# A change to a kernel

A Trainium2 kernel in raw Bass. Each change is traced through the code before it is run; then its result is given, and at the end why.

## The inputs

From the reference program:

~~~python
kernel_name = 'mk_adaln_d1_jaxref_r4_5ee368'
~~~

The reference program's inputs, by name, type and shape:

~~~text
L0_attn_x: float32 [4, 512, 512]
L0_attn_wq: float32 [512, 3072]
L0_attn_wkv_a: float32 [512, 192]
L0_attn_wkv_b: float32 [128, 4096]
L0_attn_wo: float32 [2048, 512]
L0_ffn_wa: float32 [512, 16]
L0_ffn_rg: float32 [16, 512, 256]
L0_ffn_rgb: float32 [16, 256]
L0_ffn_rw1: float32 [16, 512, 256]
L0_ffn_rb1: float32 [16, 256]
L0_ffn_rw2: float32 [16, 256, 512]
L0_ffn_rb2: float32 [16, 512]
L0_ffn_sg: float32 [2, 512, 256]
L0_ffn_sgb: float32 [2, 256]
L0_ffn_sw1: float32 [2, 512, 256]
L0_ffn_sb1: float32 [2, 256]
L0_ffn_sw2: float32 [2, 256, 512]
L0_ffn_sb2: float32 [2, 512]
L0_c: float32 [4, 512]
L0_wmod: float32 [512, 3072]
~~~

## The kernel

This version passes the check below. Parts that the changes do not touch are left out, as marked.

~~~python
from contextlib import ExitStack
import numpy as np
import concourse.bass as bass
from concourse import mybir
ALU = mybir.AluOpType
ACT = mybir.ActivationFunctionType
AX = mybir.AxisListType
F32 = mybir.dt.float32
F32R = mybir.dt.float32r
BF16 = mybir.dt.bfloat16
I32 = mybir.dt.int32
U32 = mybir.dt.uint32
B, S, D = 4, 512, 512
H, NOPE, ROPE, VD, LORA = 16, 128, 64, 128, 128
E, SH, F = 16, 2, 256
P = 128
DC = D // P
FC = F // P
TB = S // P
NT = B * TB
QD = NOPE + ROPE
KVD = NOPE + VD
SCALE = 1.0 / float(np.sqrt(NOPE + ROPE))
EPS = 1e-5
HALF = ROPE // 2
TOP = 2
PB = 2 * P
NBLK = (B * S * TOP) // PB + E
VECS = 6
class Chain:
    def __init__(self, eng, sem, base=0):
        self.eng, self.sem, self.base, self.n = eng, sem, base, 0
    def after(self, ins):
        ins.then_inc(self.sem, 1)
        self.wait()
    def wait(self):
        self.n += 1
        self.eng.wait_ge(self.sem, self.base + self.n)
class Kernel:
    def __init__(self, nc, ctx, ins, out):
        self.nc, self.ctx, self.out = nc, ctx, out
        self.ins = ins
# ... lines 43 to 46 left out
        self.hT_d = d("hT_d", [B, P, DC, 2, S], F32)
        self.cT_d = d("cT_d", [B, P, 2, S], F32)
        self.kpe_d = d("kpe_d", [B, P, 2, S], F32)
        self.c_d = d("c_d", [B, P, TB, 2, P], F32)
        self.qpe_d = d("qpe_d", [B, H, P, S], F32)
# ... lines 52 to 55 left out
        self.ident = self.sb("ident", [P, P], F32)
        self.identb = self.sb("identb", [P, P], BF16)
        self.maskb = self.sb("maskb", [P, P], BF16)
    def sb(self, name, shape, dt, ctx=None):
        return (ctx or self.ctx).enter_context(self.nc.sbuf_tensor(name, shape, dt))
    def ps(self, name, shape, dt, ctx):
        return ctx.enter_context(self.nc.psum_tensor(name, shape, dt))
    def sem(self, name):
        self.sems.append(self.nc.alloc_semaphore(name=name))
        return self.sems[-1]
# ... lines 66 to 70 left out
def split3(nc, out, pairs):
    last = None
    for n, (sh, sl, mh, ml) in enumerate(pairs):
        nc.tensor.matmul(out, sh, mh, start=n == 0, stop=False)
        nc.tensor.matmul(out, sh, ml, start=False, stop=False)
        last = nc.tensor.matmul(out, sl, mh, start=False, stop=n == len(pairs) - 1)
    return last
def stage_weights(K, Mhl, modcol):
    nc = K.nc
    with ExitStack() as ctx:
        sb = lambda n, s, d: K.sb(n, s, d, ctx)
# ... lines 82 to 94 left out
        pq = K.ps("w_pq", [P, 2, D], F32, ctx)
        pk = K.ps("w_pk", [P, 2, D], F32, ctx)
# ... lines 97 to 101 left out
        mod_mm, mod_ev, dch = K.sem("w_mod_mm"), K.sem("w_mod_ev"), K.sem("w_dch")
        mod_ok, col_t, col_ok, mod_out = K.sem("w_mod_ok"), K.sem("w_col_t"), K.sem("w_col_ok"), K.sem("w_mod_out")
        in_s = [K.sem("w_in0"), K.sem("w_in1")]
        out_s = [K.sem("w_out0"), K.sem("w_out1")]
        tr, ev_q, ev_k, mm = K.sem("w_tr"), K.sem("w_ev_q"), K.sem("w_ev_k"), K.sem("w_mm")
        hi_w, lo_w = K.sem("w_hi"), K.sem("w_lo")
        with nc.Block() as block:
# ... lines 109 to 159 left out
            def _(dve):
# ... lines 161 to 168 left out
                for v in range(VECS):
                    dve.wait_ge(mod_mm, v + 1)
                    nc.vector.tensor_copy(mrow[:, v], pm[0:B, v % 2]).then_inc(mod_ev, 1)
                dve.wait_ge(mod_ev, VECS)
                ch = Chain(dve, dch)
                for v in (1, 4):
                    nc.vector.tensor_scalar(mrow[:, v], mrow[:, v], 1.0, None, ALU.add).then_inc(mod_ev, 1)
# ... lines 176 to 182 left out
                nc.vector.tensor_scalar(msgn[:, 0], msgn[:, 0], 1.0, None, ALU.mult).then_inc(mod_ok, 1)
# ... lines 184 to 186 left out
                with dve.Fori(0, H // 2) as j:
                    for u in range(2):
                        h = j * 2 + u
                        dve.wait_ge(tr, h + 1)
                        nc.vector.tensor_copy(kvT[:, u], pk[:, u, 0:KVD]).then_inc(ev_k, 1)
                        dve.wait_ge(hi_w, h * 2 + 1)
                        nc.vector.tensor_tensor(hl[:, u, 1], pw[:, u], hl[:, u, 0].bitcast(F32),
                                                ALU.subtract).then_inc(lo_w, 1)
                        dve.wait_ge(hi_w, h * 2 + 2)
                        nc.vector.tensor_tensor(Mhl[:, bass.ds(h, 1), 1, :].rearrange("p a n -> p (a n)"), pm[:, u],
                                                Mhl[:, bass.ds(h, 1), 0, :].rearrange("p a n -> p (a n)").bitcast(F32),
                                                ALU.subtract).then_inc(lo_w, 1)
            @block.tensor
            def _(pe):
# ... lines 201 to 220 left out
                with pe.Fori(0, H // 2) as j:
                    for u in range(2):
                        h = j * 2 + u
                        pe.wait_ge(in_s[u], j * 48 + 48)
                        for c in range(DC):
                            nc.tensor.transpose(pq[:, u, c * P:(c + 1) * P], wq[:, u, c], K.ident[:, :])
                        for n in range(2):
                            t = nc.tensor.transpose(pk[:, u, n * P:(n + 1) * P], wkv[:, u, n * P:(n + 1) * P], K.ident[:, :])
# ... lines 229 to 232 left out
                        pe.wait_ge(ev_k, h + 1)
                        for c in range(DC):
                            nc.tensor.matmul(pw[:, u, c * P:(c + 1) * P], wqT[:, u, c * P:(c + 1) * P],
                                             kvT[:, u, 0:P], start=True, stop=True)
                        nc.tensor.matmul(pm[:, u], kvT[:, u, P:2 * P], wo[:, u], start=True, stop=True).then_inc(mm, 1)
                    pe.wait_ge(lo_w, j * 4 + 4)
def stage_project(K, modcol):
# ... lines 240 to 452 stand in the diff
    OFF = {0: 0, 3: 5 * P, 1: 6 * P, 2: 9 * P}
    ZERO = 4 * P
    NPT = 11 * P
    with ExitStack() as ctx:
        sb = lambda n, s, d: K.sb(n, s, d, ctx)
        hT = sb("a_hT", [P, 2, DC, 2, S], F32R)
        cT = sb("a_cT", [P, 2, 2, S], F32R)
        kpe = sb("a_kpe", [P, 2, 2, S], F32R)
        cv = sb("a_cv", [P, TB, 2, P], F32R)
        wqk = sb("a_wqk", [P, 2, 2, DC, P], F32R)
        qpe = sb("a_qpe", [P, 2, S], F32R)
        qT = sb("a_qT", [P, 2, S], F32R)
        pr = sb("a_pr", [P, TB, S], F32)
        pT = sb("a_pT", [P, 2, NPT], F32R)
        oT = sb("a_oT", [P, 2, 2, S], F32R)
        acc = sb("a_acc", [P, TB, D], F32)
        nmax = sb("a_nmax", [P, TB], F32)
        rsum = sb("a_rsum", [P, TB], F32)
        rinv = sb("a_rinv", [P, TB], F32)
# ... lines 472 to 478 left out
        w_in = [K.sem("a_w_in0"), K.sem("a_w_in1")]
        q_in = [K.sem("a_q_in0"), K.sem("a_q_in1")]
        qp, q_hi, q_lo = K.sem("a_qp"), K.sem("a_q_hi"), K.sem("a_q_lo")
        sc, mx, ex, rc, nr = K.sem("a_sc"), K.sem("a_mx"), K.sem("a_ex"), K.sem("a_rc"), K.sem("a_nr")
        pt, p_hi, p_lo = K.sem("a_pt"), K.sem("a_p_hi"), K.sem("a_p_lo")
# ... lines 484 to 489 left out
        with nc.Block() as block:
            @block.sync
            def _(sp):
                def load_w(g, u):
                    sp.dma_start(wqk[:, u].rearrange("p s c n -> p (s c n)").bitcast(F32),
                                 K.wqk_d[bass.ds(g % H, 1)].rearrange("a p s c n -> p (a s c n)")).then_inc(w_in[u], 16)
# ... lines 496 to 501 left out
                with sp.Fori(0, B * PAIRS - 1) as n:
                    for u in range(2):
                        g = n * 2 + u
                        sp.wait_ge(qp, g + 1)
# ... lines 506 to 509 left out
            def _(pool):
                def load(b):
                    s = b % 2
                    pool.dma_start(hT[:, s].rearrange("p c s n -> p (c s n)").bitcast(F32),
                                   K.hT_d[b].rearrange("p c s n -> p (c s n)")).then_inc(b_in[s], 16)
                    pool.dma_start(cT[:, s].rearrange("p s n -> p (s n)").bitcast(F32),
                                   K.cT_d[b].rearrange("p s n -> p (s n)")).then_inc(b_in[s], 16)
                    pool.dma_start(kpe[:, s].rearrange("p s n -> p (s n)").bitcast(F32),
                                   K.kpe_d[b].rearrange("p s n -> p (s n)")).then_inc(b_in[s], 16)
# ... lines 519 to 536 left out
            def _(act):
# ... lines 538 to 544 left out
                def q_high(g):
                    act.wait_ge(qp, g + 1)
                    nc.scalar.activation(qT[:, 0], psX[:, :], ACT.Copy, scale=SCALE).then_inc(q_hi, 1)
# ... lines 548 to 577 left out
            def _(dve):
# ... lines 579 to 593 left out
                def q_low(g):
                    dve.wait_ge(q_hi, g + 1)
                    nc.vector.scalar_tensor_tensor(out=qT[:, 1], in0=psX[:, :], scalar=SCALE, in1=qT[:, 0].bitcast(F32),
                                                   op0=ALU.mult, op1=ALU.subtract).then_inc(q_lo, 1)
# ... lines 598 to 604 left out
                def add_out(b, n, t, first):
                    dve.wait_ge(ot, n * 4 + t + 2)
                    part = acc[:, t]
# ... lines 608 to 721 left out
def stage_shared(K, M):
    nc = K.nc
    with ExitStack() as ctx:
        sb = lambda n, s, d: K.sb(n, s, d, ctx)
# ... lines 726 to 732 left out
        half = sb("s_half", [P, 1], F32)
# ... lines 734 to 737 left out
        st = sb("s_st", [P, 2, 6], F32)
        mv = sb("s_mv", [P, 2, 4], F32)
        hf = sb("s_hf", [P, 2, D], F32)
        hT = sb("s_hT", [P, 2, 2, D], F32R)
# ... lines 742 to 745 left out
        px = K.ps("s_px", [P, D], F32, ctx)
        pg = K.ps("s_pg", [P, 2, 2 * F], F32, ctx)
        py = K.ps("s_py", [P, 2, 512], F32, ctx)
        po = K.ps("s_po", [P, 2, D], F32, ctx)
        pl = K.ps("s_pl", [P, 512], F32, ctx)
        w_in, w_hi, w_lo, c_in = K.sem("s_w_in"), K.sem("s_w_hi"), K.sem("s_w_lo"), K.sem("s_c_in")
        x_in = [K.sem("s_x_in0"), K.sem("s_x_in1")]
        h_out = [K.sem("s_h_out0"), K.sem("s_h_out1")]
        step_v, step_p = K.sem("s_step_v"), K.sem("s_step_p")
        dch, pch, b2_ok = K.sem("s_dch"), K.sem("s_pch"), K.sem("s_b2_ok")
        var_ok, rstd, xn, x_used = K.sem("s_var_ok"), K.sem("s_rstd"), K.sem("s_xn"), K.sem("s_x_used")
        h2_ok, tr, h_hi, h_lo = K.sem("s_h2_ok"), K.sem("s_tr"), K.sem("s_h_hi"), K.sem("s_h_lo")
# ... lines 758 to 784 left out
                def tiles(j, more):
                    for u in range(2):
                        t = j * 2 + u
                        if more:
                            sp.wait_ge(x_used, t + 1)
                            load(t + 2, u)
                        sp.wait_ge(h2_ok, t + 1)
                        sp.dma_start(K.h2_d[bass.ds(t * P, P), :], h2[:, u]).then_inc(h_out[u], 16)
# ... lines 793 to 825 left out
                def tiles(j, more):
                    for u in range(2):
                        t = j * 2 + u
                        if more or not u:
                            scale((t + 1) // TB, t + 1, 1 - u)
                        base(j // 2, t, u)
# ... lines 832 to 841 left out
                def h_high(t, u):
                    act.wait_ge(tr, t + 1)
                    nc.scalar.activation(hf[:, u], px[:, :], ACT.Copy)
                    nc.scalar.activation(hT[:, u, 0], px[:, :], ACT.Copy).then_inc(h_hi, 1)
# ... lines 846 to 854 left out
                def tiles(j, more):
                    for u in range(2):
                        t = j * 2 + u
                        gelu(t, 0)
                        gelu(t, 1)
                        y_high(t, 0)
                        if more or not u:
                            h_high(t + 1, 1 - u)
                        y_high(t, 1)
                        if more or not u:
                            logits(t + 1)
# ... lines 866 to 899 left out
                def h_low(t, u):
                    dve.wait_ge(h_hi, t + 1)
                    nc.vector.tensor_tensor(hT[:, u, 1], px[:, :], hT[:, u, 0].bitcast(F32), ALU.subtract).then_inc(h_lo, 1)
# ... lines 903 to 967 left out
                def tiles(j, more):
                    for u in range(2):
                        t = j * 2 + u
                        first(t, u, 0)
                        first(t, u, 1)
                        y_trans(t, 0)
                        if more or not u:
                            transposes(t + 1, 1 - u)
                        second(t, u, 0)
                        y_trans(t, 1)
                        if more or not u:
                            router(t + 1, 1 - u)
                        second(t, u, 1)
# ... lines 981 to 991 left out
        sb = lambda n, s, d: K.sb(n, s, d, ctx)
        small = sb("r_small", [P, NS], F32)
        tok = sb("r_tok", [P, NT], I32)
# ... lines 995 to 1003 left out
        nb, first, base = sb("r_nb", [P, E], F32), sb("r_first", [P, E], F32), sb("r_base", [P, E], F32)
# ... lines 1005 to 1010 left out
        dch, sig, mb_ok, ranks, zero = K.sem("r_dch"), K.sem("r_sig"), K.sem("r_mb_ok"), K.sem("r_ranks"), K.sem("r_zero")
        pos_ok = K.sem("r_pos_ok")
        rev = small[:, 0:E]
        before = small[:, E:E + E * E].rearrange("p (e f) -> p e f", f=E)
# ... lines 1015 to 1096 left out
def stage_routed(K, M):
# ... lines 1098 to 1101 left out
    NF = 2 * FC
    with ExitStack() as ctx:
        sb = lambda n, s, d: K.sb(n, s, d, ctx)
# ... lines 1105 to 1113 left out
        bias = sb("e_bias", [P, 2, NF], F32)
# ... lines 1115 to 1120 left out
        px = K.ps("e_px", [P, DC, PB], F32, ctx)
# ... lines 1122 to 1126 left out
        w1_in, w2_in, b_in, x_in, y_out = two("e_w1_in"), two("e_w2_in"), two("e_b_in"), two("e_x_in"), two("e_y_out")
# ... lines 1128 to 1134 left out
        def run(eng, head, body, tail):
            head()
            body(0, True, LB)
            with eng.Fori(1, LB - 2) as j:
                body(j, False, LB)
            body(LB - 2, False, 1)
            body(LB - 1, False, 0)
            tail()
        with nc.Block() as block:
# ... lines 1144 to 1179 left out
                def body(j, first, left):
                    for u in range(2):
                        k = j * 2 + u
                        if left * 2 - u >= 2:
                            sp.wait_ge(w1_lo, k + 2)
                            sp.wait_ge(w1_lop, k + 2)
                            load1(k + 3, 1 - u)
                        if left:
                            sp.wait_ge(w2_lo, k + 1)
                            load2(k + 2, u)
                        if not first:
                            store(k - 2, u)
                        if left:
                            sp.wait_ge(y_ok, k * 2 + 2)
                            load_bias(k + 2, u)
# ... lines 1195 to 1201 left out
            def _(pool):
# ... lines 1203 to 1219 left out
                def body(j, first, left):
                    for u in range(2):
                        k = j * 2 + u
                        if left or not u:
                            w1_low(k + 1, 1 - u)
                        if left * 2 - u >= 2:
                            gather(k + 3, 1 - u)
                run(pool, head, body, lambda: None)
            @block.scalar
            def _(act):
# ... lines 1230 to 1260 left out
                def body(j, first, left):
                    for u in range(2):
                        k = j * 2 + u
                        if u or not first:
                            y_high(k - 1, 1 - u)
                        if left or not u:
                            w1_high(k + 1, j + u, 1 - u, u or not first)
                        w2_high(k, j, u, first)
                        if not first:
                            rows(k - 2, j - 1, u)
                        gelu(k, j, u, first)
                        if left or not u:
                            x_high(k + 1, 1 - u)
# ... lines 1274 to 1279 left out
            def _(dve):
# ... lines 1281 to 1323 left out
                def body(j, first, left):
# ... lines 1325 to 1344 left out
            def _(pe):
                def x_trans(k, j, u):
                    pe.wait_ge(x_in[u], j * 16 * PT + 16 * PT)
                    for c in range(DC):
                        for i in range(PT):
                            m = nc.tensor.transpose(px[:, c, i * P:(i + 1) * P], xg[:, u, i, c * P:(c + 1) * P], K.ident[:, :])
                    m.then_inc(tr, 1)
# ... lines 1352 to 1382 left out
                def body(j, first, left):
                    for u in range(2):
                        k = j * 2 + u
                        first_(k, u)
                        if left or not u:
                            x_trans(k + 1, j + u, 1 - u)
                        if u or not first:
                            second(k - 1, 1 - u, first)
                run(pe, head, body, lambda: second(NBLK - 1, 1, False))
def stage_combine(K, M):
    nc = K.nc
    with ExitStack() as ctx:
        sb = lambda n, s, d: K.sb(n, s, d, ctx)
# ... lines 1396 to 1401 left out
        pc = K.ps("f_pc", [E, 2, 512], F32, ctx)
        pb = K.ps("f_pb", [P, 2, D], F32, ctx)
        step_p = K.sem("f_step_p")
        at_ok, dch, o_ok, b2_in = K.sem("f_at_ok"), K.sem("f_dch"), K.sem("f_o_ok"), K.sem("f_b2_in")
        ct, ct_ok, bb = K.sem("f_ct"), K.sem("f_ct_ok"), K.sem("f_bb")
        r_in = [K.sem("f_r_in0"), K.sem("f_r_in1")]
        o_out = [K.sem("f_o_out0"), K.sem("f_o_out1")]
        with nc.Block() as block:
# ... lines 1410 to 1438 left out
            def _(pe):
                pe.wait_ge(b2_in, 16)
                with pe.Fori(0, NT // 2) as j:
                    for u in range(2):
                        t = j * 2 + u
                        pe.wait_ge(at_ok, t * 2 + 2)
                        nc.tensor.transpose(pc[:, u, 0:P], cm[:, u], K.ident[:, :]).then_inc(ct, 1)
# ... lines 1446 to 1448 left out
            def _(dve):
                def places(t, u):
                    nc.vector.tensor_copy(at[:, u], M.pos[:, :, bass.ds(t, 1)].rearrange("p k a -> p (k a)")).then_inc(at_ok, 1)
                    nc.vector.tensor_copy(cm[:, u], M.cmb[:, bass.ds(t, 1)].rearrange("p a e -> p (a e)")).then_inc(at_ok, 1)
                def tiles(j, more):
                    for u in range(2):
# ... lines 1455 to 1466 left out
                        nc.vector.tensor_tensor(o[:, u], r[:, u, 0], M.base[:, bass.ds(t, 1)].rearrange("p a n -> p (a n)"),
                                                ALU.add).then_inc(o_ok, 1)
# ... lines 1469 to 1471 left out
                for u in range(2):
                    dve.sem_inc(o_out[u], 16)
# ... lines 1474 to 1481 left out
        self.base = K.sb("base", [P, NT, D], F32, ctx)
# ... lines 1483 to 1487 left out
def program(nc, ins, out):
    with ExitStack() as ctx:
        K = Kernel(nc, ctx, ins, out)
        with ExitStack() as att:
            Mhl = K.sb("Mhl", [P, H, 2, D], F32R, att)
            modcol = K.sb("modcol", [P, B, 2, DC], F32, att)
            stage_weights(K, Mhl, modcol)
            stage_project(K, modcol)
# ... lines 1496 to 1500 left out
            stage_route(K, M)
            stage_routed(K, M)
            stage_combine(K, M)
_INS = ["L0_attn_x", "L0_attn_wq", "L0_attn_wkv_a", "L0_attn_wkv_b", "L0_attn_wo", "L0_ffn_wa", "L0_ffn_rg",
        "L0_ffn_rgb", "L0_ffn_rw1", "L0_ffn_rb1", "L0_ffn_rw2", "L0_ffn_rb2", "L0_ffn_sg", "L0_ffn_sgb",
        "L0_ffn_sw1", "L0_ffn_sb1", "L0_ffn_sw2", "L0_ffn_sb2", "L0_c", "L0_wmod"]
def constants():
# ... lines 1508 to 1514 stand in the diff
    small = np.concatenate([E - np.arange(E), (f < e).ravel(), np.arange(NBLK)]).astype(np.float32)[None, :]
    tok = (np.arange(P)[:, None] + P * np.arange(NT)[None, :]).astype(np.int32)
    return {"c_rope": rope, "c_const": const, "c_small": small, "c_tok": tok}
def kernel(**inputs):
    import concourse.bacc as _bacc
    from concourse.bass_utils import run_bass_kernel_spmd as _run
    nc = _bacc.Bacc("TRN2", target_bir_lowering=False, num_devices=1)
    arrays, ins = {}, {}
    for name, a in [(n, inputs[n]) for n in _INS] + list(constants().items()):
        a = np.ascontiguousarray(a)
        arrays[f"in_{name}"] = a
        ins[name] = nc.dram_tensor(f"in_{name}", a.shape, mybir.dt.from_np(a.dtype), kind="ExternalInput").ap()
    out = nc.dram_tensor("out_0", (B, S, D), F32, kind="ExternalOutput").ap()
    program(nc, ins, out)
    r = _run(nc, [arrays], core_ids=[0])
    return r.results[0]["out_0"]
~~~

## The check

Each version is built for the chip and then run in the instruction-level simulator with its race detector on. The run must end, and the outputs must be finite and agree with the reference within bounds. A version can fail by a data race, a semaphore race, a deadlock, NaN or inf, wrong values, a read of memory that it has not written, or a refusal by the build. The simulator fills memory that was never written with NaN and refuses most reads of bytes that still belong to an earlier tile.

## Change 1, to the kernel above

~~~diff
--- before.py
+++ after.py
@@ -240,213 +240,297 @@
     nc = K.nc
     NQ = H * ROPE
     NC = LORA + ROPE
+    GH = P // HALF
+    NG = H // GH
+    assert NG == TB == DC == 4 and ROPE + ROPE == P
     with ExitStack() as ctx:
         sb = lambda n, s, d: K.sb(n, s, d, ctx)
-        wst = sb("p_wst", [P, DC, NQ], F32)
-        wpe = sb("p_wpe", [P, DC, 2, NQ], F32R)
+        wpe = sb("p_wpe", [P, DC, 2, NG, 2, P], F32R)
         wcst = sb("p_wcst", [P, DC, NC], F32)
-        wc = sb("p_wc", [P, DC, 2, NC], F32R)
-        rope = sb("p_rope", [P, TB, ROPE], F32)
-        half = sb("p_half", [P, 1], F32)
-        x = sb("p_x", [P, 2, D], F32)
-        st = sb("p_st", [P, 2, 6], F32)
-        mv = sb("p_mv", [P, 2, 4], F32)
-        hf = sb("p_hf", [P, 2, DC, P], F32)
-        hT = sb("p_hT", [P, 2, DC, 2, P], F32R)
-        cf = sb("p_cf", [P, 2, P], F32)
-        chl = sb("p_chl", [P, 2, 2, P], F32R)
-        qk = sb("p_qk", [P, 2, H + 1, ROPE], F32)
-        rt = sb("p_rt", [P, 2, 4, H + 1, HALF], F32)
-        qr = sb("p_qr", [P, 2, H + 1, ROPE], F32)
-        qs = sb("p_qs", [P, 2, H, P], F32R)
-        ck = sb("p_ck", [P, 2, 2, 2, P], F32R)
-        px = K.ps("p_px", [P, 2, DC * P], F32, ctx)
-        pc = K.ps("p_pc", [P, 512], F32, ctx)
-        pq = K.ps("p_pq", [P, NQ], F32, ctx)
-        pt = K.ps("p_pt", [P, 2, 4 * P], F32, ctx)
-        pk = K.ps("p_pk", [P, 512], F32, ctx)
-        w_in, w_hi, w_lo = K.sem("p_w_in"), K.sem("p_w_hi"), K.sem("p_w_lo")
-        x_in = [K.sem("p_x_in0"), K.sem("p_x_in1")]
-        pch, dch = K.sem("p_pch"), K.sem("p_dch")
-        step_v, step_e = K.sem("p_step_v"), K.sem("p_step_e")
+        wc = sb("p_wc", [P, DC, 2, 2 * P], F32R)
+        tab = sb("p_tab", [P, 4, S], F32)
+        x = sb("p_x", [P, TB, D], F32)
+        st = sb("p_st", [P, TB, 6], F32)
+        mv = sb("p_mv", [P, TB, 2], F32)
+        ve = sb("p_ve", [P, TB], F32)
+        rs = sb("p_rs", [P, TB], F32)
+        half = sb("p_half", [P, TB], F32)
+        mc = sb("p_mc", [P, 2, 2, DC], F32)
+        hf = sb("p_hf", [P, 2, S], F32)
+        hT = sb("p_hT", [P, 2, DC, 2, S], F32R)
+        cf = sb("p_cf", [P, S], F32)
+        ck = sb("p_ck", [P, 2, 2, S], F32R)
+        cr = sb("p_cr", [P, TB, 2, P], F32R)
+        qc = sb("p_qc", [P, 2, 2, S], F32)
+        qr = sb("p_qr", [P, 2, 2, S], F32)
+        qs = sb("p_qs", [P, 2, 4, S], F32R)
+        kr = wcst[:, :, :].rearrange("p c n -> p (c n)")[:, 0:S]
+        wst = qs[:, :, :, :].bitcast(F32).rearrange("p a b n -> p (a b n)").rearrange("p (c n) -> p c n", c=DC)
+        px = K.ps("p_px", [P, 2, S], F32, ctx)
+        pc = K.ps("p_pc", [P, 2, S], F32, ctx)
+        pq = K.ps("p_pq", [P, 2, 2, S], F32, ctx)
+        w_in, wc_in, t_in, w_hi, w_lo = (K.sem("p_w_in"), K.sem("p_wc_in"), K.sem("p_t_in"), K.sem("p_w_hi"), K.sem("p_w_lo"))
+        x_in, pch, dch = K.sem("p_x_in"), K.sem("p_pch"), K.sem("p_dch")
+        step_v = K.sem("p_step_v")
         var_ok, rstd_ok, x_n, x_t = K.sem("p_var_ok"), K.sem("p_rstd_ok"), K.sem("p_x_n"), K.sem("p_x_t")
-        h_full, h_hi, h_lo = K.sem("p_h_full"), K.sem("p_h_hi"), K.sem("p_h_lo")
-        proj, pev = K.sem("p_proj"), K.sem("p_pev")
-        c_hi, c_lo = K.sem("p_c_hi"), K.sem("p_c_lo")
-        rot_p, rot = K.sem("p_rot_p"), K.sem("p_rot")
-        qt, q_hi, q_lo = K.sem("p_qt"), K.sem("p_q_hi"), K.sem("p_q_lo")
-        kt, k_hi, k_lo = K.sem("p_kt"), K.sem("p_k_hi"), K.sem("p_k_lo")
-        out_s = [K.sem("p_out0"), K.sem("p_out1")]
-        NOUT = 5
+        h_hi, h_full, h_lo = K.sem("p_h_hi"), K.sem("p_h_full"), K.sem("p_h_lo")
+        cp, c_hi, c_lo = K.sem("p_cp"), K.sem("p_c_hi"), K.sem("p_c_lo")
+        k_rd, k_rot, k_hi, k_lo = K.sem("p_k_rd"), K.sem("p_k_rot"), K.sem("p_k_hi"), K.sem("p_k_lo")
+        qp, q_rd, rot, q_hi, q_lo = K.sem("p_qp"), K.sem("p_q_rd"), K.sem("p_rot"), K.sem("p_q_hi"), K.sem("p_q_lo")
+        ct, r_hi, r_lo = K.sem("p_ct"), K.sem("p_r_hi"), K.sem("p_r_lo")
+        out_h, out_q = [K.sem("p_out_h0"), K.sem("p_out_h1")], [K.sem("p_out_q0"), K.sem("p_out_q1")]
+        out_k, out_c = K.sem("p_out_k"), K.sem("p_out_c")
+        def run(eng, body):
+            with eng.Fori(0, B // 2 - 1) as j:
+                body(j, False)
+            body(B // 2 - 1, True)
         with nc.Block() as block:
             @block.sync
             def _(sp):
-                xv = K.ins["L0_attn_x"].rearrange("b (t p) n -> (b t) p n", p=P)
+                def load_x(b):
+                    sp.dma_start(x[:, :, :], K.ins["L0_attn_x"][bass.ds(b, 1)].rearrange("a (t p) n -> p (a t) n", p=P)).then_inc(x_in, 16)
+                load_x(0)
+                sp.dma_start(wcst[:, :, :], K.ins["L0_attn_wkv_a"].rearrange("(c p) n -> p c n", p=P)).then_inc(wc_in, 16)
                 wqv = K.ins["L0_attn_wq"].rearrange("(c p) (h q) -> p c h q", p=P, q=QD)
                 for c in range(DC):
                     sp.dma_start(wst[:, c].rearrange("p (h q) -> p h q", q=ROPE), wqv[:, c, :, NOPE:QD]).then_inc(w_in, 16)
-                sp.dma_start(wcst[:, :, :], K.ins["L0_attn_wkv_a"].rearrange("(c p) n -> p c n", p=P)).then_inc(w_in, 16)
-                sp.dma_start(rope[:, :, :], K.ins["c_rope"].rearrange("(t p) n -> p t n", p=P)).then_inc(w_in, 16)
+                sp.dma_start(tab[:, :, :], K.ins["c_rope"].rearrange("a p n -> p a n")).then_inc(t_in, 16)
+                sp.wait_ge(x_t, DC)
+                load_x(1)
+                def body(j, last):
+                    for u in range(2):
+                        b = j * 2 + u
+                        sp.wait_ge(h_hi, b * DC + DC)
+                        sp.wait_ge(h_lo, b * DC + DC)
+                        sp.dma_start(K.hT_d[bass.ds(b, 1)].rearrange("a p c s n -> (a p) (c s n)"),
+                                     hT[:, u].rearrange("p c s n -> p (c s n)").bitcast(F32)).then_inc(out_h[u], 16)
+                        sp.wait_ge(c_lo, b + 1)
+                        sp.dma_start(K.cT_d[bass.ds(b, 1)].rearrange("a p s n -> (a p) (s n)"),
+                                     ck[:, 0].rearrange("p s n -> p (s n)").bitcast(F32)).then_inc(out_k, 16)
+                        sp.wait_ge(k_lo, b + 1)
+                        sp.dma_start(K.kpe_d[bass.ds(b, 1)].rearrange("a p s n -> (a p) (s n)"),
+                                     ck[:, 1].rearrange("p s n -> p (s n)").bitcast(F32)).then_inc(out_k, 16)
+                        for g in range(NG):
+                            sp.wait_ge(q_lo, b * NG + g + 1)
+                            for h in range(GH):
+                                sp.dma_start(K.qpe_d[bass.ds(b, 1), g * GH + h].rearrange("a (k r) n -> (a r) k n", r=HALF),
+                                             qs[h * HALF:(h + 1) * HALF, g % 2].bitcast(F32)).then_inc(out_q[g % 2], 16)
+                            if g == 1:
+                                sp.wait_ge(r_lo, b + 2)
+                                sp.dma_start(K.c_d[bass.ds(b, 1)].rearrange("a p t s n -> (a p) (t s n)"),
+                                             cr[:, :, :, :].rearrange("p t s n -> p (t s n)").bitcast(F32)).then_inc(out_c, 16)
+                                if not (last):
+                                    sp.wait_ge(x_t, b * DC + 2 * DC)
+                                    load_x(b + 2)
+                run(sp, body)
                 for u in range(2):
-                    sp.dma_start(x[:, u], xv[u]).then_inc(x_in[u], 16)
-                def tiles(j, more):
-                    b = j // 2
-                    for u in range(2):
-                        t = j * 2 + u
-                        ti = (j % 2) * 2 + u
-                        tok = ti * P
-                        if more:
-                            sp.wait_ge(x_t, t + 1)
-                            sp.dma_start(x[:, u], xv[bass.ds(t + 2, 1)].rearrange("a p n -> p (a n)")).then_inc(x_in[u], 16)
-                        sp.wait_ge(h_hi, t + 1)
-                        sp.wait_ge(h_lo, t + 1)
-                        sp.dma_start(K.hT_d[bass.ds(b, 1), :, :, :, bass.ds(tok, P)].rearrange("a p c s n -> (a p) c s n"),
-                                     hT[:, u].bitcast(F32)).then_inc(out_s[u], 16)
-                        sp.wait_ge(c_hi, t + 1)
-                        sp.wait_ge(c_lo, t + 1)
-                        sp.dma_start(K.c_d[bass.ds(b, 1), :, bass.ds(ti, 1)].rearrange("a p t s n -> (a p) (t s) n"),
-                                     chl[:, u].bitcast(F32)).then_inc(out_s[u], 16)
-                        sp.wait_ge(k_hi, t + 1)
-                        sp.wait_ge(k_lo, t + 1)
-                        sp.dma_start(K.cT_d[bass.ds(b, 1), :, :, bass.ds(tok, P)].rearrange("a p s n -> (a p) s n"),
-                                     ck[:, u, :, 0].bitcast(F32)).then_inc(out_s[u], 16)
-                        sp.dma_start(K.kpe_d[bass.ds(b, 1), :, :, bass.ds(tok, P)].rearrange("a p s n -> (a p) s n"),
-                                     ck[:, u, :, 1].bitcast(F32)).then_inc(out_s[u], 16)
-                        sp.wait_ge(q_hi, t * 4 + 4)
-                        sp.wait_ge(q_lo, t * 4 + 4)
-                        sp.dma_start(K.qpe_d[bass.ds(b, 1), :, :, bass.ds(tok, P)].rearrange("a h p n -> p (a h) n"),
-                                     qs[:, u].bitcast(F32)).then_inc(out_s[u], 16)
-                with sp.Fori(0, NT // 2 - 1) as j:
-                    tiles(j, True)
-                tiles(NT // 2 - 1, False)
-                for u in range(2):
-                    sp.wait_ge(out_s[u], 16 * NOUT * (NT // 2 + 1))
+                    sp.wait_ge(out_h[u], 16 * (B // 2 + 1))
+                    sp.wait_ge(out_q[u], 16 * GH * (B * NG // 2 + 1))
+                sp.wait_ge(out_k, 32 * (B + 1))
+                sp.wait_ge(out_c, 16 * (B + 1))
             @block.gpsimd
             def _(pool):
+                def rstd(b):
+                    pool.wait_ge(var_ok, b + 1)
+                    nc.gpsimd.tensor_tensor(rs[:, :], ve[:, :], half[:, :], ALU.pow).then_inc(rstd_ok, 1)
+                def h_low(b, v, c):
+                    pool.wait_ge(h_full, b * DC + c + 1)
+                    nc.gpsimd.tensor_tensor(hT[:, v, c, 1], hf[:, c % 2], hT[:, v, c, 0].bitcast(F32), ALU.subtract).then_inc(h_lo, 1)
+                def add(b, g):
+                    pool.wait_ge(q_rd, b * NG + g + 3)
+                    nc.gpsimd.tensor_tensor(qr[:, g % 2, 0], qc[:, 0, 0], qc[:, 1, 1], ALU.subtract)
+                    nc.gpsimd.tensor_tensor(qr[:, g % 2, 1], qc[:, 0, 1], qc[:, 1, 0], ALU.add).then_inc(rot, 1)
+                def q_low(b, g):
+                    pool.wait_ge(q_hi, b * NG + g + 1)
+                    nc.gpsimd.tensor_tensor(qs[:, g % 2, 1::2], qr[:, g % 2], qs[:, g % 2, 0::2].bitcast(F32),
+                                            ALU.subtract).then_inc(q_lo, 1)
                 nc.gpsimd.memset(half[:, :], -0.5).then_inc(pch, 1)
                 pool.wait_ge(pch, 1)
-                with pool.Fori(0, NT // 2) as j:
-                    for u in range(2):
-                        t = j * 2 + u
-                        ti = (j % 2) * 2 + u
-                        pool.wait_ge(var_ok, t + 1)
-                        nc.gpsimd.tensor_tensor(mv[:, u, 3:4], mv[:, u, 2:3], half[:, :], ALU.pow).then_inc(rstd_ok, 1)
-                        pool.wait_ge(pev, t * 2 + 2)
-                        sin = rope[:, bass.ds(ti, 1), HALF:ROPE].broadcast_to([P, H + 1, HALF])
-                        nc.gpsimd.tensor_tensor(rt[:, u, 0], qk[:, u, :, 1::2], sin, ALU.mult)
-                        nc.gpsimd.tensor_tensor(rt[:, u, 1], qk[:, u, :, 0::2], sin, ALU.mult).then_inc(rot_p, 1)
+                rstd(0)
+                for c in range(DC):
+                    h_low(0, 0, c)
+                def body(j, last):
+                    for u in range(2):
+                        b = j * 2 + u
+                        more = not (last and u)
+                        if more:
+                            rstd(b + 1)
+                        for g in range(NG):
+                            if more:
+                                for c in {0: [0], 1: [1], 2: [2, 3], 3: []}[g]:
+                                    h_low(b + 1, 1 - u, c)
+                            add(b, g)
+                            q_low(b, g)
+                run(pool, body)
             @block.scalar
             def _(act):
-                act.wait_ge(w_in, 96)
-                nc.scalar.activation(wc[:, :, 0], wcst[:, :, :], ACT.Copy).then_inc(w_hi, 1)
+                def h_high(b, j, v, c):
+                    act.wait_ge(x_t, b * DC + c + 1)
+                    act.wait_ge(out_h[v], j * 16 + 16)
+                    nc.scalar.activation(hT[:, v, c, 0], px[:, c % 2], ACT.Identity, bias=mc[:, v, 0, c:c + 1],
+                                         scale=mc[:, v, 1, c:c + 1]).then_inc(h_hi, 1)
+                def q_high(b, g):
+                    act.wait_ge(rot, b * NG + g + 2)
+                    act.wait_ge(out_q[g % 2], (b * 2 + g // 2) * (16 * GH) + 16 * GH)
+                    nc.scalar.activation(qs[:, g % 2, 0::2], qr[:, g % 2], ACT.Copy).then_inc(q_hi, 1)
+                for u in range(2):
+                    act.sem_inc(out_h[u], 16)
+                    act.sem_inc(out_q[u], 16 * GH)
+                act.sem_inc(out_k, 32)
+                act.sem_inc(out_c, 16)
                 for c in range(DC):
-                    nc.scalar.activation(wpe[:, c, 0], wst[:, c], ACT.Copy).then_inc(w_hi, 1)
-                for u in range(2):
-                    act.sem_inc(out_s[u], 16 * NOUT)
-                with act.Fori(0, NT // 2) as j:
-                    for u in range(2):
-                        t = j * 2 + u
-                        act.wait_ge(h_full, t + 1)
-                        act.wait_ge(out_s[u], j * (16 * NOUT) + 16 * NOUT)
-                        nc.scalar.activation(hT[:, u, :, 0], hf[:, u], ACT.Copy).then_inc(h_hi, 1)
-                        act.wait_ge(proj, t * 2 + 1)
-                        nc.scalar.activation(cf[:, u], pc[:, 0:LORA], ACT.Copy).then_inc(pev, 1)
-                        nc.scalar.activation(qk[:, u, H], pc[:, LORA:NC], ACT.Copy)
-                        nc.scalar.activation(chl[:, u, 0], pc[:, 0:LORA], ACT.Copy).then_inc(c_hi, 1)
-                        act.wait_ge(proj, t * 2 + 2)
-                        nc.scalar.activation(qk[:, u, 0:H].rearrange("p h q -> p (h q)"), pq[:, :], ACT.Copy).then_inc(pev, 1)
-                        act.wait_ge(kt, t + 1)
-                        nc.scalar.activation(ck[:, u, 0, 0], pk[:, 0:P], ACT.Copy)
-                        nc.scalar.activation(ck[0:ROPE, u, 0, 1], pk[0:ROPE, P:2 * P], ACT.Copy)
-                        nc.scalar.activation(ck[ROPE:P, u, 0, 1], pk[0:ROPE, P:2 * P], ACT.Copy).then_inc(k_hi, 1)
-                        for g in range(4):
-                            act.wait_ge(qt, t * 4 + g + 1)
-                            nc.scalar.activation(qs[0:ROPE, u, 4 * g:4 * g + 4].rearrange("p h n -> p (h n)"), pt[0:ROPE, g % 2],
-                                                 ACT.Copy, scale=SCALE).then_inc(q_hi, 1)
+                    h_high(0, 0, 0, c)
+                act.wait_ge(wc_in, 16)
+                nc.scalar.activation(wc[:, :, 0, 0:P], wcst[:, :, 0:LORA], ACT.Copy).then_inc(w_hi, 1)
+                for e in range(2):
+                    part = wcst[:, :, LORA + e:NC:2]
+                    for i in range(2):
+                        o = P + (e * 2 + i) * HALF
+                        nc.scalar.activation(wc[:, :, 0, o:o + HALF], part, ACT.Copy).then_inc(w_hi, 1)
+                act.wait_ge(w_in, 16 * DC)
+                for c in range(DC):
+                    for e in range(2):
+                        nc.scalar.activation(wpe[:, c, 0, :, e].rearrange("p g (h r) -> p g h r", r=HALF),
+                                             wst[:, c, e::2].rearrange("p (g h r) -> p g h r", h=GH, r=HALF),
+                                             ACT.Copy).then_inc(w_hi, 1)
+                def body(j, last):
+                    for u in range(2):
+                        b = j * 2 + u
+                        more = not (last and u)
+                        act.wait_ge(cp, b * 2 + 1)
+                        nc.scalar.activation(cf[:, :], pc[:, 0], ACT.Copy)
+                        act.wait_ge(out_k, b * 32 + 32)
+                        nc.scalar.activation(ck[:, 0, 0], pc[:, 0], ACT.Copy).then_inc(c_hi, 1)
+                        act.wait_ge(k_rot, b + 1)
+                        nc.scalar.activation(ck[:, 1, 0], kr, ACT.Copy).then_inc(k_hi, 1)
+                        for g in range(NG):
+                            if more:
+                                for c in {0: [0], 1: [1], 2: [2, 3], 3: []}[g]:
+                                    h_high(b + 1, j + u, 1 - u, c)
+                            if g == 1:
+                                act.wait_ge(ct, b + 1)
+                                act.wait_ge(out_c, b * 16 + 16)
+                                nc.scalar.activation(cr[:, :, 0], pc[:, 0].rearrange("p (t n) -> p t n", t=TB), ACT.Copy).then_inc(r_hi, 1)
+                            q_high(b, g)
+                run(act, body)
             @block.vector
             def _(dve):
-                dve.wait_ge(w_hi, 1)
-                nc.vector.tensor_tensor(wc[:, :, 1], wcst[:, :, :], wc[:, :, 0].bitcast(F32), ALU.subtract).then_inc(w_lo, 1)
+                def norm(b, v):
+                    ch = Chain(dve, dch, b * (2 * TB + 1))
+                    nc.vector.tensor_copy(mc[:, v], modcol[:, bass.ds(b, 1)].rearrange("p a v c -> p (a v) c"))
+                    dve.wait_ge(x_in, b * 16 + 16)
+                    for t in range(TB):
+                        ch.n += 1
+                        nc.vector.bn_stats(st[:, t], x[:, t]).then_inc(ch.sem, 1)
+                    dve.wait_ge(ch.sem, ch.base + ch.n)
+                    dve.sem_inc(step_v, 1)
+                    for t in range(TB):
+                        ch.n += 1
+                        nc.vector.bn_aggr(mv[:, t], st[:, t]).then_inc(ch.sem, 1)
+                    dve.wait_ge(ch.sem, ch.base + ch.n)
+                    nc.vector.tensor_scalar(ve[:, :], mv[:, :, 1], EPS, None, ALU.add).then_inc(var_ok, 1)
+                    dve.wait_ge(rstd_ok, b + 1)
+                    for t in range(TB):
+                        m = nc.vector.tensor_scalar(x[:, t], x[:, t], mv[:, t, 0:1], rs[:, t:t + 1], ALU.subtract, ALU.mult)
+                    m.then_inc(x_n, 1)
+                def h_whole(b, v, c, first=False):
+                    dve.wait_ge(h_hi, b * DC + c + 1)
+                    if not (first and c < 2):
+                        dve.wait_ge(h_lo, b * DC + c - 1)
+                    nc.vector.tensor_scalar(hf[:, c % 2], px[:, c % 2], mc[:, v, 1, c:c + 1], mc[:, v, 0, c:c + 1],
+                                            ALU.mult, ALU.add).then_inc(h_full, 1)
+                dve.sem_inc(q_rd, 2)
+                for credit in (r_lo, k_rd, rot):
+                    dve.sem_inc(credit, 1)
+                norm(0, 0)
                 for c in range(DC):
-                    dve.wait_ge(w_hi, c + 2)
-                    nc.vector.tensor_tensor(wpe[:, c, 1], wst[:, c], wpe[:, c, 0].bitcast(F32), ALU.subtract).then_inc(w_lo, 1)
-                def norm(j, u):
-                    t = j * 2 + u
-                    dve.wait_ge(x_in[u], j * 16 + 16)
-                    ch = Chain(dve, dch, t * 4)
-                    nc.vector.bn_stats(st[:, u], x[:, u]).then_inc(ch.sem, 1)
-                    ch.wait()
-                    dve.sem_inc(step_v, 1)
-                    ch.after(nc.vector.bn_aggr(mv[:, u, 0:2], st[:, u]))
-                    nc.vector.tensor_scalar(mv[:, u, 2:3], mv[:, u, 1:2], EPS, None, ALU.add).then_inc(var_ok, 1)
-                    dve.wait_ge(rstd_ok, t + 1)
-                    nc.vector.tensor_scalar(x[:, u], x[:, u], mv[:, u, 0:1], mv[:, u, 3:4], ALU.subtract, ALU.mult).then_inc(x_n, 1)
-                    return ch
-                with dve.Fori(0, NT // 2) as j:
-                    b = j // 2
-                    for u in range(2):
-                        t = j * 2 + u
-                        ti = (j % 2) * 2 + u
-                        ch = norm(j, u)
-                        dve.wait_ge(x_t, t + 1)
-                        ca = modcol[:, bass.ds(b, 1), 1, :].rearrange("p a c -> p (a c)").unsqueeze(2).broadcast_to([P, DC, P])
-                        sa = modcol[:, bass.ds(b, 1), 0, :].rearrange("p a c -> p (a c)").unsqueeze(2).broadcast_to([P, DC, P])
-                        pxv = px[:, u].rearrange("p (c n) -> p c n", c=DC)
-                        ch.after(nc.vector.tensor_tensor(hf[:, u], pxv, ca, ALU.mult))
-                        nc.vector.tensor_tensor(hf[:, u], hf[:, u], sa, ALU.add).then_inc(h_full, 1)
-                        dve.wait_ge(h_hi, t + 1)
-                        nc.vector.tensor_tensor(hT[:, u, :, 1], hf[:, u], hT[:, u, :, 0].bitcast(F32), ALU.subtract).then_inc(h_lo, 1)
-                        dve.wait_ge(c_hi, t + 1)
-                        nc.vector.tensor_tensor(chl[:, u, 1], cf[:, u], chl[:, u, 0].bitcast(F32), ALU.subtract).then_inc(c_lo, 1)
-                        dve.wait_ge(pev, t * 2 + 2)
-                        cos = rope[:, bass.ds(ti, 1), 0:HALF].broadcast_to([P, H + 1, HALF])
-                        nc.vector.tensor_tensor(rt[:, u, 2], qk[:, u, :, 0::2], cos, ALU.mult)
-                        ch.after(nc.vector.tensor_tensor(rt[:, u, 3], qk[:, u, :, 1::2], cos, ALU.mult))
-                        dve.wait_ge(rot_p, t + 1)
-                        nc.vector.tensor_tensor(qr[:, u, :, 0:HALF], rt[:, u, 2], rt[:, u, 0], ALU.subtract)
-                        nc.vector.tensor_tensor(qr[:, u, :, HALF:ROPE], rt[:, u, 3], rt[:, u, 1], ALU.add).then_inc(rot, 1)
-                        dve.wait_ge(k_hi, t + 1)
-                        nc.vector.tensor_tensor(ck[:, u, 1, 0], pk[:, 0:P], ck[:, u, 0, 0].bitcast(F32), ALU.subtract)
-                        for r in (slice(0, ROPE), slice(ROPE, P)):
-                            m = nc.vector.tensor_tensor(ck[r, u, 1, 1], pk[0:ROPE, P:2 * P],
-                                                        ck[0:ROPE, u, 0, 1].bitcast(F32), ALU.subtract)
-                        m.then_inc(k_lo, 1)
-                        for g in range(4):
-                            dve.wait_ge(q_hi, t * 4 + g + 1)
-                            part = lambda r: qs[r, u, 4 * g:4 * g + 4].rearrange("p h n -> p (h n)")
-                            nc.vector.scalar_tensor_tensor(out=part(slice(ROPE, P)), in0=pt[0:ROPE, g % 2], scalar=SCALE,
-                                                           in1=part(slice(0, ROPE)).bitcast(F32),
-                                                           op0=ALU.mult, op1=ALU.subtract).then_inc(q_lo, 1)
-                        assert ch.n == 4
+                    h_whole(0, 0, c, True)
+                dve.wait_ge(w_hi, 5)
+                nc.vector.tensor_tensor(wc[:, :, 1, 0:P], wcst[:, :, 0:LORA], wc[:, :, 0, 0:P].bitcast(F32), ALU.subtract).then_inc(w_lo, 1)
+                for e in range(2):
+                    part = wcst[:, :, LORA + e:NC:2]
+                    for i in range(2):
+                        o = P + (e * 2 + i) * HALF
+                        nc.vector.tensor_tensor(wc[:, :, 1, o:o + HALF], part, wc[:, :, 0, o:o + HALF].bitcast(F32),
+                                                ALU.subtract).then_inc(w_lo, 1)
+                for c in range(DC):
+                    for e in range(2):
+                        dve.wait_ge(w_hi, 5 + c * 2 + e + 1)
+                        v_ = lambda s: wpe[:, c, s, :, e].rearrange("p g (h r) -> p g h r", r=HALF)
+                        nc.vector.tensor_tensor(v_(1), wst[:, c, e::2].rearrange("p (g h r) -> p g h r", h=GH, r=HALF),
+                                                v_(0).bitcast(F32), ALU.subtract).then_inc(w_lo, 1)
+                dve.wait_ge(t_in, 16)
+                def body(j, last):
+                    for u in range(2):
+                        b = j * 2 + u
+                        more = not (last and u)
+                        if more:
+                            norm(b + 1, 1 - u)
+                        dve.wait_ge(c_hi, b + 1)
+                        nc.vector.tensor_tensor(ck[:, 0, 1], pc[:, 0], ck[:, 0, 0].bitcast(F32), ALU.subtract).then_inc(c_lo, 1)
+                        dve.wait_ge(cp, b * 2 + 2)
+                        dve.wait_ge(rot, b * NG + 1)
+                        nc.vector.tensor_tensor(qc[:, 0, 0], pc[:, 1], tab[:, 2], ALU.mult)
+                        nc.vector.tensor_tensor(qc[ROPE:P, 1, 0], pc[0:ROPE, 1], tab[0:ROPE, 3], ALU.mult)
+                        nc.vector.tensor_tensor(qc[0:ROPE, 1, 0], pc[ROPE:P, 1], tab[ROPE:P, 3], ALU.mult).then_inc(k_rd, 1)
+                        dve.wait_ge(k_rd, b + 2)
+                        nc.vector.tensor_tensor(kr, qc[:, 0, 0], qc[:, 1, 0], ALU.add).then_inc(k_rot, 1)
+                        for g in range(NG):
+                            dve.wait_ge(qp, b * NG + g + 1)
+                            dve.wait_ge(rot, b * NG + g + 1)
+                            for k in range(2):
+                                m = nc.vector.tensor_tensor(qc[:, k], pq[:, g % 2], tab[:, k:k + 1].broadcast_to([P, 2, S]), ALU.mult)
+                            m.then_inc(q_rd, 1)
+                            if g == 0:
+                                dve.wait_ge(k_hi, b + 1)
+                                nc.vector.tensor_tensor(ck[:, 1, 1], kr, ck[:, 1, 0].bitcast(F32), ALU.subtract).then_inc(k_lo, 1)
+                            if more:
+                                for c in {0: [0], 1: [1], 2: [2, 3], 3: []}[g]:
+                                    h_whole(b + 1, 1 - u, c)
+                            if g == 1:
+                                dve.wait_ge(r_hi, b + 1)
+                                nc.vector.tensor_tensor(cr[:, :, 1], pc[:, 0].rearrange("p (t n) -> p t n", t=TB),
+                                                        cr[:, :, 0].bitcast(F32), ALU.subtract).then_inc(r_lo, 1)
+                run(dve, body)
             @block.tensor
             def _(pe):
-                pe.wait_ge(w_lo, DC + 1)
-                with pe.Fori(0, NT // 2) as j:
-                    for u in range(2):
-                        t = j * 2 + u
-                        pe.wait_ge(x_n, t + 1)
-                        for c in range(DC):
-                            m = nc.tensor.transpose(px[:, u, c * P:(c + 1) * P], x[:, u, c * P:(c + 1) * P], K.ident[:, :])
-                        m.then_inc(x_t, 1)
-                        pe.wait_ge(h_lo, t + 1)
-                        hs = [(hT[:, u, c, 0], hT[:, u, c, 1]) for c in range(DC)]
-                        split3(nc, pc[:, 0:NC], [(*hs[c], wc[:, c, 0], wc[:, c, 1]) for c in range(DC)]).then_inc(proj, 1)
-                        for n in range(NQ // 512):
-                            w = slice(n * 512, (n + 1) * 512)
-                            m = split3(nc, pq[:, w], [(*hs[c], wpe[:, c, 0, w], wpe[:, c, 1, w]) for c in range(DC)])
-                        m.then_inc(proj, 1)
-                        pe.wait_ge(rot, t + 1)
-                        nc.tensor.transpose(pk[:, 0:P], cf[:, u], K.ident[:, :])
-                        nc.tensor.transpose(pk[0:ROPE, P:2 * P], qr[:, u, H], K.ident[:, :]).then_inc(kt, 1)
-                        for g in range(4):
-                            if g >= 2:
-                                pe.wait_ge(q_lo, t * 4 + g - 1)
-                                pe.sem_inc(step_e, 1)
-                            for i in range(4):
-                                m = nc.tensor.transpose(pt[0:ROPE, g % 2, i * P:(i + 1) * P], qr[:, u, 4 * g + i], K.ident[:, :])
-                            m.then_inc(qt, 1)
-                        pe.wait_ge(k_lo, t + 1)
-                        pe.wait_ge(q_lo, t * 4 + 4)
+                def x_trans(b, c, first=False):
+                    if not (first and c < 2):
+                        pe.wait_ge(h_full, b * DC + c - 1)
+                    for t in range(TB):
+                        m = nc.tensor.transpose(px[:, c % 2, t * P:(t + 1) * P], x[:, t, c * P:(c + 1) * P], K.ident[:, :])
+                    m.then_inc(x_t, 1)
+                pe.wait_ge(x_n, 1)
+                for c in range(DC):
+                    x_trans(0, c, True)
+                def product(out, u, w):
+                    return split3(nc, out, [(w(c, 0), w(c, 1), hT[:, u, c, 0], hT[:, u, c, 1]) for c in range(DC)])
+                def body(j, last):
+                    for u in range(2):
+                        b = j * 2 + u
+                        more = not (last and u)
+                        pe.wait_ge(h_lo, b * DC + DC)
+                        pe.wait_ge(r_lo, b + 1)
+                        pe.wait_ge(k_rd, b + 1)
+                        pe.wait_ge(w_lo, 5)
+                        for n in range(2):
+                            product(pc[:, n], u, lambda c, s: wc[:, c, s, n * P:(n + 1) * P]).then_inc(cp, 1)
+                        pe.wait_ge(w_lo, 5 + 2 * DC)
+                        for g in range(NG):
+                            pe.wait_ge(q_rd, b * NG + g + 1)
+                            for e in range(2):
+                                m = product(pq[:, g % 2, e], u, lambda c, s: wpe[:, c, s, g, e])
+                            m.then_inc(qp, 1)
+                            if more:
+                                pe.wait_ge(x_n, b + 2)
+                                for c in {0: [0], 1: [1], 2: [2, 3], 3: []}[g]:
+                                    x_trans(b + 1, c)
+                            if g == 1:
+                                pe.wait_ge(c_lo, b + 1)
+                                for t in range(TB):
+                                    m = nc.tensor.transpose(pc[:, 0, t * P:(t + 1) * P], cf[:, t * P:(t + 1) * P], K.ident[:, :])
+                                m.then_inc(ct, 1)
+                run(pe, body)
 def stage_attention(K, Mhl):
     nc = K.nc
     PAIRS = H // 2
@@ -1508,7 +1592,9 @@
     inv = (np.float32(1.0) / np.float32(10000.0) ** (np.arange(HALF, dtype=np.float32) * np.float32(2.0)
                                                      / np.float32(ROPE))).astype(np.float32)
     ang = (np.arange(S, dtype=np.float32)[:, None] * inv[None, :]).astype(np.float32)
-    rope = np.concatenate([np.cos(ang), np.sin(ang)], axis=1).astype(np.float32)
+    cos, sin = np.tile(np.cos(ang).T, (P // HALF, 1)), np.tile(np.sin(ang).T, (P // HALF, 1))
+    sign = np.where(np.arange(P) < ROPE, 1.0, -1.0)[:, None]
+    rope = np.stack([cos * SCALE, sin * SCALE, cos, sin * sign]).astype(np.float32)
     k, m = np.arange(P)[:, None], np.arange(P)[None, :]
     const = np.stack([k == m, np.where(m > k, -1e30, 0.0), k < m]).astype(np.float32)
     e, f = np.arange(E)[:, None], np.arange(E)[None, :]
~~~

### Trace

1. The hunks in order.
 - Stage setup: `wpe`, `wc`, `x`, `hT`, `ck`, `qs` and others are reshaped from per-tile to per-batch. `kr` aliases `wcst` and `wst` aliases `qs`. PSUM becomes `px` 2, `pc` 2 and `pq` 4 banks. The semaphores are renamed and split.
 - Sync: loads of `x` per batch, weights and `tab`; stores with counts on `out_h`, `out_k`, `out_q`, `out_c`.
 - GpSimd: `rstd`, `h_low`, `add`, `q_low`.
 - Scalar: credits, `h_high`, weight highs, `cf`, `ck`, `cr`, `q_high`.
 - Vector: `norm` with a `Chain` base, `h_whole`, weight lows, rotation.
 - Tensor: `x_trans`, products, transposes of `cf`.
 - `constants`: `rope` becomes [4, 128, 512].

2. Space, per partition in bytes. wpe 32768, wcst 3072, wc 8192, tab 8192, x 8192, hf 4096, hT 32768, cf 2048, ck 8192, cr 4096, qc 8192, qr 8192, qs 16384: 144384. Small ones: st 96, mv 32, ve 16, rs 16, half 16, mc 64: 240. Mhl 65536, modcol 128, ident 512, identb 256, maskb 256. Total 211312. The Trainium skill (SBUF) gives about 208 KiB usable. It fits by about 1,500 on the printed tensors; lines 43 to 46 and 52 to 55 could hold more and are not shown. PSUM comes to 2+2+4 = 8 banks of 2 KiB, exactly full.

3. Loads. `load_x(0)` fills `x` and raises `x_in` to 16; `norm(0, 0)` waits `b * 16 + 16` = 16. `load_x(1)` waits `x_t` >= 4, after all four transposes of batch 0 have read `x`, and the scaling in place came before them. `w_in` is waited at 64, the whole of four DMAs; `wc_in` and `t_in` at 16. No partial count is used.

4. First transposes, batch 0. `x_trans(0, 2)` writes `px[:, 0]` after `h_full` >= 1. `h_full` 1 comes from `h_whole` c=0, which waited `h_hi` >= 1, so Scalar's read of that bank is finished too. Scalar and Vector do not meet in one bank, since Vector waits `h_hi`. `hf[:, 0]` is rewritten at c=2 after `h_lo` >= 1. These close.

5. Are `mc` and the credits ordered? `mc[:, 0]` is written by the copy at the head of `norm(0, 0)`; Scalar first reads it after `x_t`, which follows `x_n`, raised by a later Vector instruction. `rot` is raised by Vector's credit 1 and by GpSimd's `add`, which needs `q_rd` >= 3; the credit gives 2 and the third comes from Vector after `rot` was credited. No wait on `rot` has two possible sources. `out_h`, `out_q`, `out_k` and `out_c` get their credit on Scalar before any store that could raise them, since each store follows a Scalar `h_hi`, `c_hi`, `q_hi` or `r_hi`.

6. The aliases. `wst` lies in `qs`; the first write of `qs` by `q_high(0, 0)` needs `rot` >= 2, hence an `add`, hence Vector's `q_rd` increment, which Vector issues after waiting on the weight highs and issuing the lows. Vector runs FIFO, so its reads of `wst` precede it. `kr` in `wcst` is written by Vector after `w_hi` >= 5 and after `dve.wait_ge(k_rd, b + 2)`, which a Vector product behind its own lows meets. Both close.

7. Chain counts in `norm`. The base is `ch = Chain(dve, dch, b * (2 * TB + 1))`, so 9 per batch with TB = 4. What raises `dch`? The first loop does `ch.n += 1` and `nc.vector.bn_stats(st[:, t], x[:, t]).then_inc(ch.sem, 1)` four times. The second loop does the same with `bn_aggr` four times. The copy `nc.vector.tensor_copy(mc[:, v], modcol[...])` has no `then_inc`. The `ve` instruction raises `var_ok`, the scaling raises `x_n`, and `dve.sem_inc(step_v, 1)` is another semaphore. So is there a ninth increment anywhere in the stage? `dch` is named only at its allocation and in this `Chain`; the whole stage body is printed, and `Chain.__init__` increments nothing. The count per batch is 8.

8. By hand. Batch 0: base 0. After four `bn_stats`, `dch` reaches 4 and the wait is for 0+4 = 4. After four `bn_aggr` it reaches 8 and the wait is for 8. Both pass, and batch 0 goes on with `var_ok` = 1, `rstd_ok` = 1 and `x_n` = 1.
 Batch 1, called as `norm(b + 1, 1 - u)` with j=0, u=0: base 9. `x_in` >= 32 is met by `load_x(1)`. Four `bn_stats` take `dch` from 8 to 12. The line `dve.wait_ge(ch.sem, ch.base + ch.n)` asks for 9+4 = 13. The next increments of `dch` are the `bn_aggr` that stand behind this wait on the same queue. Nothing else can raise it, so Vector stops for good.

9. What follows the stop. GpSimd waits in `rstd(1)` on `var_ok` >= 2. Tensor finishes `cp` for batch 0 and the product of g=0 (`q_rd` credit 2), then waits `x_n` >= 2. Scalar writes `cf` and `ck[:, 0, 0]` with `out_k` at 32, then waits `k_rot` >= 1, which Vector would raise. Sync stores `hT` for batch 0 and waits `c_lo` >= 1. No engine can release another.

10. Could something else be met before that? The instructions issued until then are the loads, batch 0's norm, transposes, `hT` parts, the weight splits and the first products. Waits for the products: `h_lo` >= 4, `r_lo` >= 1, `k_rd` >= 1 and `w_lo` >= 5, then `w_lo` >= 13 and `q_rd` >= 1; the lows issued are 1+4 and 8, so 5 and 13 match, and the `q_rd` credit is 2. `w_hi` highs are 5 and 8, matching `5 + c * 2 + e + 1` up to 13. Operand shapes: `wst[:, c, e::2]` has 512 elements and splits into g=4, h=4, r=32; `wpe[:, c, 0, :, e]` splits alike. GpSimd's operands are all in SBUF, so the rule that it cannot touch PSUM (Trainium skill, PSUM) holds. `qc[ROPE:P, 1, 0]` takes one PSUM and one SBUF input, both from the same start partition.

11. Weighing. The fault in step 8 holds on every schedule: a wait for 13 on a semaphore that can hold at most 12, with its remaining producers behind it on the same engine. No race, bad operand or unwritten read was found among the instructions that run before it. The remaining doubt is a build refusal for space, which the printed sum does not reach. The forecast is a hang in Vector's `norm` for batch 1.

Verdict before the run: it deadlocks (chance of passing: 2 in 100).

### Result

The version deadlocked.

~~~text
DeadlockException: Deadlock detected!
simulate(): machine quiescent with 18 timeline(s) still parked — deadlock:
  core 0 I-1222: parked on SemWait { wait: SyncWait { sync_type: semaphore, id: 136, ant_name: Some("p_x_n"), wait_mode: sem_ge_imm, wait_value: Some(2), wait_reg: None }, receive_overhead_ns: 12 }
  core 0 I-450: parked on SemWait { wait: SyncWait { sync_type: semaphore, id: 143, ant_name: Some("p_c_lo"), wait_mode: sem_ge_imm, wait_value: Some(1), wait_reg: None }, receive_overhead_ns: 0 }
  core 0 I-594: parked on SemWait { wait: SyncWait { sync_type: semaphore, id: 134, ant_name: Some("p_var_ok"), wait_mode: sem_ge_imm, wait_value: Some(2), wait_reg: None }, receive_overhead_ns: 35 }
[cut]
~~~

## Trying a fix

Steps 7 and 8 found this. The printed waits fit: `p_x_n` for 2 (Tensor), `p_c_lo` for 1 (sync), `p_var_ok` for 2 (GpSimd); all need Vector past `norm(1, 1)`. The message is cut before any `dch` line. The base must advance by 8 per batch.

~~~diff
--- before.py
+++ after.py
@@ -417,5 +417,5 @@
             def _(dve):
                 def norm(b, v):
-                    ch = Chain(dve, dch, b * (2 * TB + 1))
+                    ch = Chain(dve, dch, b * (2 * TB))
                     nc.vector.tensor_copy(mc[:, v], modcol[:, bass.ds(b, 1)].rearrange("p a v c -> p (a v) c"))
                     dve.wait_ge(x_in, b * 16 + 16)
~~~

Batch 1 now waits for 12 and 16, batch 3 for 28 and 32, exactly the increments issued. The uncounted `mc` copy is covered for Scalar by the later Vector increment of `x_n`. No space is added. Recounted store totals close: `out_h` 48, `out_q` 576, `out_k` 160, `out_c` 80. The remaining risk is a fault in the steady loop or in the left-out attention lines, which the hang kept from running. Chance of passing: 88 in 100.

The patched version failed with a data race.

~~~text
RaceCondition: Single-core race (core 0)
WRITE(p_qc) without proper synchronization with prior op READ(p_qc) which is DVE instruction #123, but this WRITE is only synchronized with DVE instructions through #122.
Prior Instruction I-957 : DVE TensorTensor wait:S[p_k_rd]>=2 out=[dt.float32@p_wcst_set:[[768, 128], [1, 512]]] in=[dt.float32@p_qc_set:[[2048, 128], [1, 512]], dt.float32@p_qc_set+1024:[[2048, 128], [1, 512]]] op=AluOpType.add  update:S[p_k_rot]++1
Current Instruction I-960 : DVE TensorTensor wait:S[p_rot]>=1 out=[dt.float32@p_qc_set:[[2048, 128], [1, 1024]]] in=[dt.float32@p_pq_set:[[2048, 128], [1, 1024]], dt.float32@p_tab_set:[[2048, 128], [0, 2], [1, 512]]] op=AluOpType.mult 
~~~

### A second try, on top of the first

The first fault is gone: the run now passes the `norm` wait and reports another fault which the hang hid. The message sets READ I-957, the `kr` sum over `qc[:, 0, 0]` and `qc[:, 1, 0]`, against WRITE I-960, the first product of g=0 into `qc[:, 0]`. Both are Vector instructions. Between them stand `qp` and `rot` >= 1 at batch 0. The credit alone meets `rot`, and `qp` follows Tensor, which waits for nothing raised by the sum. Queue order is not accepted as proof of completion, so Vector knows only #122. The change shared `qc` between both rotations. A repair can let Vector see `k_rot` before the loop; waiting for b + 1 there does so, since each batch raises it once.

~~~diff
--- before.py
+++ after.py
@@ -476,4 +476,5 @@
                         dve.wait_ge(k_rd, b + 2)
                         nc.vector.tensor_tensor(kr, qc[:, 0, 0], qc[:, 1, 0], ALU.add).then_inc(k_rot, 1)
+                        dve.wait_ge(k_rot, b + 1)
                         for g in range(NG):
                             dve.wait_ge(qp, b * NG + g + 1)
~~~

The wait names the very instruction that reads `qc`, and its producer stands ahead of it, so it cannot hang. Later rewrites of `qc` wait on `rot` from `add`. Other same-engine reuses recount as covered: `kr` and `qr` through `q_rd` and `rot`, `mv` through `x_n`, `ck` through `out_k`. What remains is a race in later batches or a fault in left-out lines. Chance of passing: 85 in 100.

The patched version passed the check.

The run confirms both edits together; the base alone raced, the wait alone was not tried, and the patched version was not run on a chip. The patch cures both faults and keeps the whole change. With the added wait, Vector starts the g=0 products only after the `kr` sum has finished. Moving `dve.wait_ge(k_hi, b + 1)` above the loop should order them too, since `k_hi` follows `k_rot`; that is untried. The wait need not stand before the loop, as the second try has it; ahead of the first g=0 product is enough. In the first try, `p_x_n` and `p_var_ok` do not need Vector past `norm(1, 1)`: that call itself raises both, behind the wait for 13.

## Why change 1 failed

Two rules decide the case, both read from the code and the runs. A chain's base must advance by exactly the increments issued per use. The old code used `t * 4` and closed with `assert ch.n == 4`; the rewrite dropped that assert. A chip would hang too on the first fault, since no instruction can supply the missing increment; this was not run on one.

The second rule is the race check's: before an engine overwrites bytes that its own earlier compute instruction read, a wait, directly or through other engines, or an explicit drain must show it that the read has finished. A credit shows nothing of that kind. In later batches the g=0 wait on `rot` asks for the count that Vector had already waited for ahead of the key rotation, so it does not show the sum finished there either. Whether a chip would overwrite `qc` before the sum has read it is not shown by these runs. The old rotation kept its products in `rt`, apart per parity `u`. After reading `rt`, Vector waited on `k_hi`, which Scalar raised after `kt`, and Tensor raised `kt` only after waiting on `rot`, so the reads were known finished before `rt[:, u]` came round again.

The trace in hindsight. Steps 7 and 8 decided the deadlock, and step 9 named the parked waits that the message prints. Step 1 is wrong in a detail: `wpe` and `wc` hold weights and were regrouped, not turned from per-tile to per-batch. The space sum of step 2 rested on a total with lines left out; the run reached simulation, so the build did not refuse it and that doubt is settled. Step 10 traced the order only of instructions ahead of the stop and checked no more than operands behind it, so the race on `qc`, which lay behind it, was outside its reach; the second run showed it. Its list of the instructions issued until then is incomplete: it leaves out the `hT` store and the writes of `cf` and `ck[:, 0, 0]` that step 9 names, and batch 1's `mc` copy and four `bn_stats`. The patched version passed with the whole stage run.

To carry over. When a per-tile chain is rewritten per batch, count the `then_inc` on its semaphore in one call and compare that with the multiplier in the base, trying the second call and not only the first, where the base is 0. When a buffer is shared between two uses on one engine, find the wait that shows the first use finished, and do not count a credit, or an increment that does not follow that use, as one.
